# A change to a kernel

A Trainium2 kernel in Tile for eight cores. Each change is traced through the code before it is run; then its result is given, and at the end why.

## The inputs

From the reference program:

~~~python
kernel_name = 'mk_vit_tower_postln_d1_tok_img256_r4_fcc871'
~~~

The reference program's inputs, by name, type and shape, before any split over the cores:

~~~text
x: bfloat16 [8, 64, 128, 64]
L0_tok_W: bfloat16 [64, 1152]
L0_attn_Q: bfloat16 [8, 64, 64]
L0_attn_E: bfloat16 [8, 64, 64]
L0_ffn_Wr: bfloat16 [64, 8]
L0_ffn_br: bfloat16 [8]
L0_ffn_W1: bfloat16 [8, 64, 64]
L0_ffn_b1: bfloat16 [8, 64]
L0_ffn_g1: bfloat16 [8, 64]
L0_ffn_be1: bfloat16 [8, 64]
L0_ffn_m1: bfloat16 [8, 64]
L0_ffn_v1: bfloat16 [8, 64]
L0_ffn_W2: bfloat16 [8, 64, 64]
L0_ffn_b2: bfloat16 [8, 64]
L0_ffn_g2: bfloat16 [8, 64]
L0_ffn_be2: bfloat16 [8, 64]
L0_ffn_m2: bfloat16 [8, 64]
L0_ffn_v2: bfloat16 [8, 64]
L0_ffn_Wo: bfloat16 [8, 64, 64]
L0_ffn_bo: bfloat16 [8, 64]
~~~

## The kernel

This version passes the check below.

~~~python
import ml_dtypes
import numpy as np
from concourse import bass, mybir
from concourse.libnrt import PhysicalAddress, get_dma_mask_from_physical, logical_to_physical_core_id
BF = mybir.dt.bfloat16
F32 = mybir.dt.float32
AF = mybir.ActivationFunctionType
OP = mybir.AluOpType
ET = mybir.EngineType
AX = mybir.AxisListType
NARM = 512
LN_EPS = 1e-5
BN_EPS = 1e-3
def input_shard_spec():
    return {"x": (None, None, None, ("core_a", "core_b", "hbm"))}
def _consts():
    e64 = np.eye(64)
    half = np.arange(128) // 64
    same = (half[:, None] == half[None, :]).astype(np.float64)
    cen64 = e64 - 1.0 / 64
    f = np.concatenate([np.arange(9), np.arange(9)])
    p = np.arange(16)
    ang = 2 * np.pi * f[:, None] * p[None, :] / 16
    dft = np.where(np.arange(18)[:, None] < 9, np.cos(ang), -np.sin(ang)) / 4
    d4 = np.zeros((128, 64))
    for ob in range(4):
        d4[ob * 18 : ob * 18 + 18, ob * 16 : ob * 16 + 16] = dft
    ii = np.concatenate([e64, e64], axis=0)
    c1 = d4[:72]
    u = np.arange(128) % 64
    mask = (u[:, None] <= np.arange(64)[None, :]).astype(np.float64)
    em = np.zeros((128, 4, 8))
    for g in range(4):
        em[:64, g, 2 * g] = 1 / 64
        em[64:, g, 2 * g + 1] = 1 / 64
    cc = np.concatenate([cen64, cen64], 0)
    cm = np.zeros((128, 128))
    cm[:64, :64] = cen64
    cm[64:, 64:] = cen64
    c2 = np.concatenate([mask, cc / 2, same / 64, cc, em.reshape(128, 32), np.ones((128, 128)), cm], axis=1)
    mi = np.zeros((8, 128, 8, 128))
    for pid in range(8):
        mi[pid, :, :pid, :] = np.concatenate([ii, ii], 1)[:, None, :]
    b = lambda a: np.ascontiguousarray(a.astype(ml_dtypes.bfloat16))
    return b(c1), b(c2), b(mi.reshape(8, 128, 1024))
def kernel(tc, ins, outs):
    nc = tc.nc
    out = outs[0]
    G = [list(range(8))]
    c1_np, c2_np, mi_np = _consts()
    c1_d = nc.inline_tensor(c1_np, name="c_one")
    c2_d = nc.inline_tensor(c2_np, name="c_two")
    mi_d = nc.inline_tensor(mi_np, name="c_mi")
    with (
        tc.sbuf_pool(name="sb", bufs=1) as sb,
        tc.psum_pool(name="ps", bufs=8) as pp,
        tc.manual_schedule(engines={ET.PE, ET.DVE, ET.Activation, ET.SP}),
    ):
        cnt = [0]
        def T(shape, dt=BF, name=None):
            return sb.tile(shape, dt, name=name)
        def P(shape=(128, 512), dt=F32):
            cnt[0] += 1
            return pp.tile(list(shape), dt, name=f"ps{cnt[0]}", tag="ps")
        def mm(o, lhsT, rhs, start=True, stop=True, skip=True):
            return nc.tensor.matmul(o, lhsT=lhsT, rhs=rhs, start=start, stop=stop, skip_group_check=skip)
        def flat(ap):
            n = len(ap.shape) - 1
            names = " ".join("abcdef"[:n])
            return ap.rearrange(f"p {names} -> p ({names})")
        v, s, gps = nc.vector, nc.scalar, nc.gpsimd
        D, A = v.tensor_copy, s.copy
        H = [slice(0, 64), slice(64, 128)]
        w16 = T([72, 16, 64], name="w16")
        W = ins["L0_tok_W"].rearrange("(oo ob) (k c) -> (ob k) oo c", ob=4, k=18)
        xs = T([128, 4, 136, 8], name="xs")
        xin = ins["x"].rearrange("(b h) c t v -> b (h c) (t v)", h=2)
        d4 = T([72, 64], name="d4")
        qd = T([128, 8, 64], name="qd")
        q_in = ins["L0_attn_Q"].rearrange("h i j -> i h j")
        e_n = T([64, 8, 64], name="e_n")
        c2 = T([128, 608], name="c2")
        mi = T([128, 8, 128], name="mi")
        w1r = T([128, 8, 64], name="w1r")
        w1_in = ins["L0_ffn_W1"].rearrange("e d h -> d e h")
        w2b = T([128, 4, 128], name="w2b")
        w2_in = ins["L0_ffn_W2"].rearrange("(g e) h k -> e h g k", e=2)
        wo = T([128, 4, 64], name="wo")
        wr = T([128, 8], name="wr")
        br = T([1, 8], name="br")
        bo = T([128, 4, 64], name="bo")
        vec = T([8, 5, 128], name="vec")
        xl = lambda eng, b4: eng.dma_start(out=flat(xs[:, b4, 0:128, :]), in_=xin[b4])
        nc.sync.dma_start(out=w16[:], in_=W)
        s.dma_start(out=d4[:], in_=c1_d[:, :])
        xl(nc.sync, 0)
        xl(s, 1)
        xl(nc.sync, 2)
        xl(s, 3)
        s.preload_act_table_set("natural_log_exp_and_others")
        nc.sync.dma_start(out=vec[4:8, 4, :], in_=ins["L0_ffn_v2"].rearrange("(g e) h -> g (e h)", g=4))
        nc.sync.dma_start(out=qd[H[0]], in_=q_in)
        nc.sync.dma_start(out=qd[H[1]], in_=q_in)
        nc.sync.dma_start(out=c2[:], in_=c2_d[:, :])
        pid = nc.sync.partition_id()
        nc.sync.dma_start(out=mi[:].rearrange("p r m -> p (r m)"), in_=mi_d[bass.ds(pid, 1), :, :].rearrange("o p r -> (o p) r"))
        nc.sync.dma_start(out=e_n[:], in_=ins["L0_attn_E"].rearrange("h i j -> i h j"))
        one = T([128, 128], name="one")
        ident_t = T([128, 128], name="ident")
        dup_t = T([128, 2, 64], name="dup")
        gps.memset(one[:], 1.0)
        for h in range(2):
            gps.affine_select(dup_t[H[h]], one[H[h]].rearrange("p (a m) -> p a m", a=2), [[0, 2], [-1, 64]], OP.is_equal, 0.0, base=0, channel_multiplier=1)
        gps.affine_select(ident_t[:], one[:], [[-1, 128]], OP.is_equal, 0.0, base=0, channel_multiplier=1)
        dup, ident = flat(dup_t[:]), ident_t[:]
        dup_ii = dup_t[:, 0, :]
        mask, cen_h, ones, cen2 = c2[:, 0:64], c2[:, 64:128], c2[:, 128:256], c2[:, 256:320]
        emask = c2[:, 320:352].rearrange("p (g e) -> p g e", g=4)
        onesf = c2[:, 352:480]
        cenm = c2[:, 480:608].rearrange("p (h d) -> p h d", h=2)
        names = ["b1", "g1", "be1", "m1", "v1", "b2", "g2", "be2", "m2", "v2"]
        vl = lambda eng, i: eng.dma_start(out=vec[i // 5 * 4 : i // 5 * 4 + 4, i % 5, :], in_=ins["L0_ffn_" + names[i]].rearrange("(g e) h -> g (e h)", g=4))
        for i in (4, 1, 0, 3, 2, 5, 8, 7):
            vl(gps, i)
        vl(nc.sync, 6)
        evs = [T([128, 7, 256], name=f"ev2_{hf}") for hf in range(2)]
        warm = T([128, 128], name="warm")
        v.memset(warm[:], 0.0)
        eps_ln = T([128, 1], F32, name="eps_ln")
        v.memset(eps_ln[:], LN_EPS)
        eps_bn = T([128, 1], F32, name="eps_bn")
        v.memset(eps_bn[:], BN_EPS)
        v.memset(w2b[:], 0.0)
        g0b = T([128, 2, 2, 4, 2, 64], name="g0b")
        v.memset(g0b[:], 0.0)
        w1s = T([128, 2, 8, 64], name="w1s")
        v.memset(w1s[:], 0.0)
        nc.sync.dma_start(out=w1r[H[0]], in_=w1_in)
        nc.sync.dma_start(out=w1r[H[1]], in_=w1_in)
        nc.sync.dma_start(out=w2b[H[0], :, 0:64], in_=w2_in[0])
        nc.sync.dma_start(out=w2b[H[1], :, 64:128], in_=w2_in[1])
        nc.sync.dma_start(out=wo[:], in_=ins["L0_ffn_Wo"].rearrange("(g e) k d -> (e k) g d", e=2))
        def warmup(n, cols=512):
            wps = P()
            for _ in range(n):
                mm(wps[:, 0:cols], warm[:], warm[:, 0:1].to_broadcast([128, cols]))
        warmup(6)
        wt2 = T([128, 16, 16, 4], name="wt2")
        for ib in range(4):
            wp = P((128, 4, 64))
            for o in range(4):
                for d in range(2):
                    mm(wp[H[d], o, :], w16[:, ib * 4 + o, :], d4[:])
            (D if ib % 2 else A)(wt2[:, :, ib * 4 : ib * 4 + 4, :], wp[:].rearrange("c oo (ob p) -> c p oo ob", ob=4))
        warmup(1)
        z = T([128, 2, 4, 128], name="z")
        sn = T([128, 4, 2, 64], name="sn")
        st2 = T([128, 2, 4, 128], name="st2")
        def pad(b4):
            D(xs[:, b4, 128:136, :], xs[:, b4, 127:128, :].to_broadcast([128, 8, 8]))
        def conv(b4):
            zt = [P((128, 128)) for _ in range(2)]
            for q in range(8):
                for par in range(2):
                    p = 2 * q + par
                    for hf in range(2):
                        mm(zt[hf][H[par], :], flat(wt2[H[hf], p]), xs[H[hf], b4, p : p + 121 : 8, :].rearrange("p n v -> p v n"), start=q == 0, stop=q == 7)
            return zt
        def zevac(b4, zt):
            D(z[:, 0, b4, :], zt[0][:])
            A(z[:, 1, b4, :], zt[1][:])
        def dups(b4):
            dp = P((128, 2, 128))
            mm(dp[:], dup, z[:, :, b4, :])
            return dp
        def dups_evac(b4, dp, eng):
            eng(st2[:, :, b4, :], dp[:])
        def tokens(b4, sp):
            for hf in range(2):
                mm(sp[:, hf, b4 % 2], z[:, hf, b4, :], dup_ii, start=hf == 0 and b4 % 2 == 0)
        def tokens_evac(bp, sp):
            D(sn[:, 2 * bp : 2 * bp + 2].rearrange("p a h i -> p h a i"), sp[:])
        qs = T([128, 4, 2, 512], name="qs")
        def queries(bp, hq):
            qp = [P((128, 2, 256)) for _ in range(2)]
            for hf in range(2):
                for k in range(2):
                    hp = 2 * hq + k
                    mm(qp[hf][:, k], flat(qd[H[hf], 2 * hp : 2 * hp + 2, :]), flat(st2[H[hf], hf, 2 * bp : 2 * bp + 2, :]), start=k == 0)
            return qp
        def queries_evac(bp, hq, qp, engs):
            for hf in range(2):
                engs[hf](qs[:, 2 * hq : 2 * hq + 2, hf, bp * 256 : bp * 256 + 256], qp[hf][:])
        at = T([128, 2, 2, 2, 512], name="at")
        def scores(hf, bp):
            ab = [P((128, 2, 4, 64)) for _ in range(2)]
            for bb in range(2):
                for sub in range(2):
                    b4 = bp * 2 + bb
                    c0 = b4 * 128 + sub * 64
                    for h2 in range(2):
                        mm(ab[h2][H[sub], bb], st2[H[h2], hf, b4, sub * 64 : sub * 64 + 64], qs[H[h2], :, hf, c0 : c0 + 64], start=bb == 0)
            return ab
        def scores_evac(hf, bp, ab, pool):
            for h2 in range(2):
                dst = at[:, hf, bp, h2, :].rearrange("p (x t) -> p x t", t=64)
                mk = mask.unsqueeze(1).to_broadcast([128, 8, 64])
                if h2 == 1 and pool:
                    raw = T([128, 512], name=f"raw{hf}{bp}")
                    A(raw[:], flat(ab[h2][:]))
                    pool.tensor_tensor(dst, raw[:].rearrange("p (x t) -> p x t", t=64), mk, OP.mult)
                else:
                    v.tensor_tensor(dst, ab[h2][:].rearrange("p b h t -> p (b h) t"), mk, OP.mult)
        def scores_evac_split(hf, bp, ab):
            dst = [at[:, hf, bp, h2, :].rearrange("p (x t) -> p x t", t=64) for h2 in range(2)]
            mk = mask.unsqueeze(1).to_broadcast([128, 8, 64])
            raw = T([128, 512], name=f"raw{hf}{bp}")
            def second():
                v.tensor_tensor(dst[0], ab[0][:].rearrange("p b h t -> p (b h) t"), mk, OP.mult)
                v.tensor_tensor(dst[1], raw[:].rearrange("p (x t) -> p x t", t=64), mk, OP.mult)
            return lambda: A(raw[:], flat(ab[1][:])), second
        pad(0)
        zt0 = conv(0)
        pad(1)
        zt1 = conv(1)
        zevac(0, zt0)
        pad(2)
        zt2 = conv(2)
        zevac(1, zt1)
        dp0 = dups(0)
        dp1 = dups(1)
        pad(3)
        zt3 = conv(3)
        rsv = T([8, 128], F32, name="rsv")
        s.activation(rsv[:], vec[:, 4, :], AF.Ln, bias=eps_bn[0:8])
        s.activation(rsv[:], rsv[:], AF.Exp, scale=-0.5)
        dups_evac(0, dp0, D)
        dups_evac(1, dp1, A)
        zevac(2, zt2)
        sp0 = P((128, 2, 2, 64))
        tokens(0, sp0)
        tokens(1, sp0)
        dp2 = dups(2)
        sp1 = P((128, 2, 2, 64))
        tokens(2, sp1)
        zevac(3, zt3)
        q0 = queries(0, 0)
        tokens_evac(0, sp0)
        dups_evac(2, dp2, A)
        tokens(3, sp1)
        dp3 = dups(3)
        queries_evac(0, 0, q0, (A, A))
        tokens_evac(1, sp1)
        dups_evac(3, dp3, A)
        srow = T([8, 128], name="srow")
        v.tensor_tensor(srow[:], rsv[:], vec[:, 1, :], OP.mult)
        s_d = nc.dram_tensor("s_rows", [8, 128], BF)
        sbc = T([128, 2, 512], name="sbc")
        nc.sync.dma_start(out=s_d[:, :], in_=srow[:])
        nc.sync.dma_start(out=flat(sbc[:]), in_=s_d[:, :].rearrange("r h -> (r h)").unsqueeze(0).to_broadcast([128, 1024]))
        nc.sync.dma_start(out=wr[H[0], :], in_=ins["L0_ffn_Wr"][:, :])
        nc.sync.dma_start(out=wr[H[1], :], in_=ins["L0_ffn_Wr"][:, :])
        nc.sync.dma_start(out=br[:], in_=ins["L0_ffn_br"].rearrange("(o e) -> o e", o=1))
        for e in range(2):
            nc.sync.dma_start(out=bo[H[e]], in_=ins["L0_ffn_bo"].rearrange("(g e) d -> e g d", e=2)[e].unsqueeze(0).to_broadcast([64, 4, 64]))
        trow = T([8, 128], name="trow")
        tmp8 = T([8, 128], F32, name="tmp8")
        tv_ = T([128, 2, 4], F32, name="tv_")
        nt2 = T([128, 4], F32, name="nt2")
        gps.tensor_tensor(tmp8[:], vec[:, 0, :], vec[:, 3, :], OP.subtract)
        warmup(1, 256)
        gp = P((128, 4, 64))
        for b4 in range(4):
            for hf in range(2):
                mm(gp[H[hf], b4, :], sn[:, b4, hf, :], sn[:, b4, hf, :], start=b4 == 0)
        gc = T([128, 256], name="gc")
        D(gc[:], flat(gp[:]))
        q1 = queries(0, 1)
        queries_evac(0, 1, q1, (D, A))
        every = T([128, 8, 256], name="every")
        with tc.collective(replica_groups=G, shared_outs=[every[:]], sems=1, stream="gram") as cc:
            (recv,) = cc.sems
            cc.remote_dma_broadcast_einops(every[:], gc[:], remote_sem=recv, repeat="R p f -> S p R f")
            cc.wait_inc(recv, 16, acquire=[every[:]])
        gps.tensor_tensor(tmp8[:], tmp8[:], srow[:], OP.mult)
        gps.tensor_tensor(trow[:], tmp8[:], vec[:, 2, :], OP.add)
        q0 = queries(1, 0)
        q1 = queries(1, 1)
        ab00 = scores(0, 0)
        ab10 = scores(1, 0)
        queries_evac(1, 0, q0, (D, A))
        queries_evac(1, 1, q1, (D, A))
        ept = P((128, 264))
        ep = ept[:, 0:256].rearrange("p (h k) -> p h k", h=4)
        for hp in range(4):
            for h2 in range(2):
                mm(ep[H[h2], hp], e_n[:, 2 * hp + h2, :], cen2[0:64, :], start=hp == 0)
        mm(ept[:, 256:264], trow[:], ident[0:8, 0:8], start=False)
        gs = P((128, 2, 4, 64))
        for hf in range(2):
            for b4 in range(4):
                for h2 in range(2):
                    mm(gs[H[h2], hf, b4], sn[0:64, b4, hf, :], sn[0:64, b4, hf, :], start=b4 == 0 and hf == 0)
        ab01 = scores(0, 1)
        scores_evac(0, 0, ab00, gps)
        pf = [P((128, 4, 64)) for _ in range(2)]
        for r in range(8):
            for hf in range(2):
                mm(flat(pf[hf][:]), mi[H[hf], r, :], every[H[hf], r, :], start=r == 0, stop=r == 7)
        scores_evac(1, 0, ab10, v)
        ab11 = scores(1, 1)
        scores_evac(0, 1, ab01, gps)
        ab11a, ab11d = scores_evac_split(1, 1, ab11)
        og = T([128, 2, 256], name="og")
        A(flat(og[:]), flat(gs[:]))
        epair = T([128, 4, 64], name="epair")
        A(flat(tv_[:]), ept[:, 256:264])
        gps.tensor_scalar_mul(nt2[:], tv_[:, 1, :], -1.0)
        A(epair[:], ep)
        for k in range(2):
            if k == 1:
                ab11a()
            for h2 in range(2):
                A(g0b[H[h2], 0, k, :, h2, :], pf[k][H[h2]])
                v.tensor_tensor(g0b[H[h2], 1, 1 - k, :, h2, :], pf[1 - k][H[h2]], og[H[h2], 1 - k, :].rearrange("p (b j) -> p b j", b=4), OP.add)
        ab11d()
        wom = T([128, 4], F32, name="wom")
        bom = T([128, 4], F32, name="bom")
        woc = T([128, 4, 64], name="woc")
        rb = T([128, 4, 64], name="rb")
        rc = T([128, 4, 64], name="rc")
        def centre_a():
            v.tensor_reduce(wom[:], wo[:], AX.X, OP.add)
        def centre_b():
            v.tensor_reduce(bom[:], bo[:], AX.X, OP.add)
        def centre_c():
            v.scalar_tensor_tensor(woc[:], wom[:].unsqueeze(2).to_broadcast([128, 4, 64]), -1.0 / 64, wo[:], OP.mult, OP.add)
            v.scalar_tensor_tensor(rb[:], bom[:].unsqueeze(2).to_broadcast([128, 4, 64]), -1.0 / 64, bo[:], OP.mult, OP.add)
            v.scalar_tensor_tensor(rc[:], tv_[:, 1, :].unsqueeze(2).to_broadcast([128, 4, 64]), 64.0, woc[:], OP.mult, OP.mult)
            v.tensor_tensor(rc[:], rc[:], rb[:], OP.add)
        wr8 = T([128, 8], name="wr8")
        w2s = T([128, 4, 128], name="w2s")
        cvec = T([8, 2, 64], name="cvec")
        def ffn_params_c():
            cv = P((8, 2, 64))
            for hf in range(2):
                for g in range(4):
                    mm(cv[:, hf], emask[:, g, :], (rc if g in ((0, 1) if hf == 0 else (1, 3)) else rb)[:, g, :], start=hf == 0 and g == 0, stop=g == 3)
            return lambda: D(cvec[:], cv[:])
        for hf in range(2):
            gps.tensor_tensor(flat(w1s[H[hf], hf]), sbc[H[hf], 0, :], flat(w1r[H[hf]]), OP.mult)
        gps.tensor_tensor(flat(w2s[:]), sbc[:, 1, :], flat(w2b[:]), OP.mult)
        bt = T([128, 4, 2, 512], name="bt")
        h1 = T([128, 512], name="h1")
        def b_local(bp, hf):
            bk = [P((128, 2, 4, 64)) for _ in range(2)]
            for bb in range(2):
                for sub in range(2):
                    for h2 in range(2):
                        mm(bk[sub][H[h2], bb], sn[H[sub], bp * 2 + bb, hf, :], at[H[sub], hf, bp, h2, bb * 256 : bb * 256 + 256], start=bb == 0, stop=False)
            return bk
        def b_prefix(bp, hf, bk, sub):
            for bb in range(2):
                b4 = bp * 2 + bb
                c0 = b4 * 128 + sub * 64
                mm(bk[sub][:, bb], flat(g0b[:, sub, hf, b4]), qs[:, :, hf, c0 : c0 + 64], start=False)
        def b_evac(bp, hf, bk, sub, eng=None):
            dst = bt[:, :, hf, :].rearrange("p hp (b sb t) -> p sb b hp t", sb=2, b=4)[:, sub, bp * 2 : bp * 2 + 2]
            (eng or (A if sub == 0 else D))(dst, bk[sub][:])
        b0 = b_local(0, 0)
        b1 = b_local(0, 1)
        b_prefix(0, 0, b0, 0)
        b_evac(0, 0, b0, 0)
        b_prefix(0, 1, b1, 1)
        b_evac(0, 1, b1, 1, A)
        b_prefix(0, 0, b0, 1)
        b_evac(0, 0, b0, 1)
        b_prefix(0, 1, b1, 0)
        b_evac(0, 1, b1, 0)
        centre_a()
        def yproj(bp):
            c0 = bp * 256
            yp = P((128, 256))
            for hf in range(2):
                mm(yp[H[hf], :], cen_h, flat(st2[:, hf, bp * 2 : bp * 2 + 2, :]), start=True, stop=False)
            for hp in range(4):
                for hf in range(2):
                    mm(yp[H[hf], :], epair[:, hp, :], bt[:, hp, hf, c0 : c0 + 256], start=False, stop=hp == 3)
            return yp
        lnt = [[T([128, 256], dt, name=f"{n}{bp}") for n, dt in (("sq", BF), ("lv", F32), ("rs", F32))] for bp in range(2)]
        def ln_a(bp, yp):
            sq, lv, rs = lnt[bp]
            s.activation(sq[:], yp[:], AF.Square)
        def ln_m(bp):
            sq, lv, rs = lnt[bp]
            vp1 = P((128, 256))
            mm(vp1[:], ones, sq[:])
            return vp1
        def ln_b0(bp, vp1):
            sq, lv, rs = lnt[bp]
            s.activation(lv[:], vp1[:], AF.Ln, bias=eps_ln[:])
            s.activation(rs[:], lv[:], AF.Exp, scale=-0.5)
        def ln_b1(bp, yp):
            sq, lv, rs = lnt[bp]
            v.tensor_tensor(h1[:, bp * 256 : bp * 256 + 256], yp[:], rs[:], OP.mult)
        b0 = b_local(1, 0)
        b1 = b_local(1, 1)
        for hf, bk in ((0, b0), (1, b1)):
            for sub in (1, 0):
                b_prefix(1, hf, bk, sub)
                b_evac(1, hf, bk, sub)
        y0 = yproj(0)
        ln_a(0, y0)
        centre_b()
        centre_c()
        s.mul(wr8[:], wr[:], 0.125)
        y1 = yproj(1)
        ln_a(1, y1)
        vp0 = ln_m(0)
        vp1 = ln_m(1)
        ln_b0(0, vp0)
        ln_b1(0, y0)
        ln_b0(1, vp1)
        warmup(1)
        ffn_params_c()()
        ln_b1(1, y1)
        a1 = T([128, 2, 4, 512], name="a1")
        h2t = T([128, 2, 4, 512], name="h2t")
        def layer1(g, hf, eng):
            zp = P()
            mm(zp[:], flat(w1s[:, hf, 2 * g : 2 * g + 2, :]), h1[:])
            def evac():
                b1 = tv_[:, 0, g : g + 1]
                if eng is A:
                    s.activation(a1[:, hf, g, :], zp[:], AF.Relu, bias=b1)
                else:
                    v.tensor_scalar(a1[:, hf, g, :], zp[:], b1, 0.0, OP.add, OP.max)
            return evac
        def layer2(g, hf, alloc=P):
            zp = alloc()
            mm(zp[:], w2s[:, g, :], a1[:, hf, g, :])
            return zp
        t4 = lambda ap: ap.rearrange("p (b t) -> p b t", b=4)
        wb = lambda g: wbc[:, g, :].unsqueeze(1).to_broadcast([128, 4, 128])
        h2r = T([128, 2, 2, 512], name="h2r")
        def l2_relu(g, hf, zp):
            s.activation(h2r[:, hf, int(g != 2), :], zp[:], AF.Relu, bias=tv_[:, 1, g : g + 1])
        def l2_mul(g, hf, eng=v):
            eng.tensor_tensor(t4(h2t[:, hf, g, :]), t4(h2r[:, hf, int(g != 2), :]), wb(g), OP.mult)
        def l2_max(g, hf, zp):
            v.scalar_tensor_tensor(t4(h2t[:, hf, g, :]), t4(zp[:]), nt2[:, g : g + 1], wb(g), OP.max, OP.mult)
        def oproj_c(hf, yp):
            for l in range(4):
                for b in range(4):
                    nc.tensor.matmul(yp[b * 32 : b * 32 + 32, l * 64 : l * 64 + 64], lhsT=wtl[:, l, :], rhs=cvec[:, hf], start=l == 0, stop=False, skip_group_check=True, tile_position=(0, b * 32))
        def oproj_h(hf, yp):
            for l in range(4):
                mm(yp[:, l * 64 : l * 64 + 64], h1[:].rearrange("p (m l) -> p l m", l=4)[:, l, :], cenm[:, hf, :], start=False, stop=False)
        def oproj(hf, yp, gs_, last=False):
            for g in gs_:
                for l in range(4):
                    mm(yp[:, l * 64 : l * 64 + 64], h2t[:, hf, g, :].rearrange("p (m l) -> p l m", l=4)[:, l, :], woc[:, g, :], start=False, stop=last and g == gs_[-1])
        t64 = lambda ap: ap.rearrange("p (l d) -> p l d", l=4)
        l2t = [(T([128, 256], name=f"sq2_{hf}"), T([128, 4], F32, name=f"vs{hf}"), T([128, 4], F32, name=f"rs2_{hf}"), T([128, 256], name=f"o{hf}")) for hf in range(2)]
        def ln2_a0(hf, yp):
            sq, vs, rs, o = l2t[hf]
            s.activation(sq[:], yp[:], AF.Square)
        def ln2_a1(hf, yp):
            sq, vs, rs, o = l2t[hf]
            v.tensor_reduce(vs[:], t64(sq[:]), AX.X, OP.add)
        def ln2_b0(hf, yp):
            sq, vs, rs, o = l2t[hf]
            s.activation(vs[:], vs[:], AF.Ln, bias=eps_ln[:], scale=1.0 / 64)
            s.activation(rs[:], vs[:], AF.Exp, scale=-0.5)
        def ln2_b1(hf, yp):
            sq, vs, rs, o = l2t[hf]
            v.tensor_tensor(t64(o[:]), t64(yp[:]), rs[:].unsqueeze(2).to_broadcast([128, 4, 64]), OP.mult)
        gathered = []
        def phys(arm, rank):
            base = arm.logical - arm.logical % 8
            return logical_to_physical_core_id(base + rank, arm.node_id_4, trn_type="TRN2")
        def gather(hf):
            ev2 = evs[hf]
            o = l2t[hf][3]
            with tc.collective(replica_groups=G, shared_outs=[ev2[:]], sems=1, stream=f"out{hf}") as cc:
                (recv,) = cc.sems
                for arm in tc.SwitchCoreId([ET.Pool], n=NARM):
                    r = arm.logical % 8
                    dst = phys(arm, 0)
                    pa = PhysicalAddress.from_phys(dst, node_id=arm.node_id_4)
                    if r:
                        cc.remote_dma(
                            ev2[:, r - 1, :],
                            o[:],
                            remote_sem=recv,
                            pid=pa.pnc,
                            routing_id=pa.rid,
                            dma_engine_mask=get_dma_mask_from_physical(arm.pa.phys, dst),
                        )
                    else:
                        cc.wait_entry_barrier(synchronizes=[ev2[:]])
                        total = sum(bin(get_dma_mask_from_physical(phys(arm, k), dst)).count("1") for k in range(1, 8))
                        cc.wait_inc(recv, total, acquire=[ev2[:]])
            gathered.append(ev2)
        def half(k, pair, eng):
            zp = P((128, 2, 256))
            for i, (g, hf) in enumerate(pair):
                mm(zp[:, i], flat(w1s[:, hf, 2 * g : 2 * g + 2, :]), h1[:, k * 256 : k * 256 + 256], start=i == 0)
            def evac(i):
                g, hf = pair[i]
                dst, b1 = a1[:, hf, g, k * 256 : k * 256 + 256], tv_[:, 0, g : g + 1]
                if eng is A:
                    s.activation(dst, zp[:, i], AF.Relu, bias=b1)
                else:
                    v.tensor_scalar(dst, zp[:, i], b1, 0.0, OP.add, OP.max)
            return evac
        pair0, pair1 = ((3, 0), (2, 0)), ((1, 0), (0, 0))
        f0 = half(0, pair0, A)
        f0(0)
        f0(1)
        f1 = half(0, pair1, D)
        f1(0)
        lg = P((128, 8))
        mm(lg[:], onesf[0:1, :], br[:], start=True, stop=False)
        for b4 in range(4):
            mm(lg[:], h1[:, b4 * 128 : b4 * 128 + 128], wr8[:], start=False, stop=b4 == 3)
        nmx = T([128, 1], F32, name="nmx")
        v.tensor_reduce(nmx[:], lg[:], AX.X, OP.max, negate=True)
        f1(1)
        ex = T([128, 8], F32, name="ex")
        es = T([128, 1], F32, name="es")
        s.activation(ex[:], lg[:], AF.Exp, bias=nmx[:], accum_out=es[:])
        f0 = half(1, pair0, A)
        f1 = half(1, pair1, D)
        e01 = layer1(0, 1, A)
        e31 = layer1(3, 1, D)
        f0(0)
        f0(1)
        wx = T([128, 8], name="wx")
        ri = T([128, 1], F32, name="ri")
        v.reciprocal(ri[:], es[:])
        v.tensor_scalar(wx[:], ex[:], ri[:], None, OP.mult)
        f1(0)
        f1(1)
        e01()
        wtp = P((8, 4, 32))
        mm(wtp[:], wx[:], ident.rearrange("p (t l) -> p l t", l=4))
        wbp = P((128, 4, 128))
        for g in range(4):
            for e in range(2):
                mm(wbp[H[e], g, :], wx[:, 2 * g + e : 2 * g + e + 1].to_broadcast([128, 64]), ident, start=g == 0)
        z30 = layer2(3, 0)
        wtl = T([8, 4, 32], name="wtl")
        A(wtl[:], wtp[:])
        l2_relu(3, 0, z30)
        wbc = T([128, 4, 128], name="wbc")
        D(wbc[:], wbp[:])
        e31()
        z10 = layer2(1, 0)
        z20 = layer2(2, 0)
        l2_relu(2, 0, z20)
        e11 = layer1(1, 1, A)
        e11()
        z00 = layer2(0, 0)
        l2_mul(3, 0, gps)
        l2_mul(2, 0, gps)
        l2_max(1, 0, z10)
        e21 = layer1(2, 1, A)
        e21()
        z01 = layer2(0, 1)
        l2_max(0, 0, z00)
        l2_relu(0, 1, z01)
        yo0 = P((128, 256))
        oproj_c(0, yo0)
        oproj_h(0, yo0)
        z11 = layer2(1, 1)
        l2_max(1, 1, z11)
        z31 = layer2(3, 1)
        l2_max(3, 1, z31)
        z21 = layer2(2, 1)
        l2_relu(2, 1, z21)
        l2_mul(0, 1, gps)
        oproj(0, yo0, (1, 0, 3, 2), True)
        yo1 = P((128, 256))
        oproj_c(1, yo1)
        oproj_h(1, yo1)
        ln2_a0(0, yo0)
        ln2_a1(0, yo0)
        l2_mul(2, 1)
        oproj(1, yo1, (1, 3, 0, 2), True)
        ln2_b0(0, yo0)
        ln2_b1(0, yo0)
        gather(0)
        ln2_a0(1, yo1)
        ln2_a1(1, yo1)
        ln2_b0(1, yo1)
        ln2_b1(1, yo1)
        gather(1)
        ov = out.rearrange("(b f) (r th l) d -> f b th r (l d)", f=2, r=8, l=4)
        for arm in tc.SwitchCoreId([ET.SP], n=NARM):
            if arm.logical % 8 == 0:
                for hf in range(2):
                    for b in range(4):
                        nc.sync.dma_start(out=ov[hf, b, :, 0], in_=l2t[hf][3][b * 32 : b * 32 + 32, :])
                for hf in range(2):
                    for b in range(4):
                        nc.sync.dma_start(out=ov[hf, b, :, 1:8], in_=gathered[hf][b * 32 : b * 32 + 32, :, :])
~~~

## The check

Each version is built for the chip and then run in the instruction-level simulator with its race detector on. The run must end, and the outputs must be finite and agree with the reference within bounds. A version can fail by a data race, a semaphore race, a deadlock, NaN or inf, wrong values, a read of memory that it has not written, or a refusal by the build. The simulator fills memory that was never written with NaN and refuses most reads of bytes that still belong to an earlier tile. Tile gives a tile its slot at its first write; tiles of one tag take their slots in the order in which the code first writes them, while other ready work may be reordered; a deadlock over slots is found when the kernel is built.

## Change 1, to the kernel above

~~~diff
--- before.py
+++ after.py
@@ -597,11 +597,11 @@
         ln2_b1(1, yo1)
         gather(1)
         ov = out.rearrange("(b f) (r th l) d -> f b th r (l d)", f=2, r=8, l=4)
-        for arm in tc.SwitchCoreId([ET.SP], n=NARM):
+        queues = (nc.sync, nc.scalar)
+        for arm in tc.SwitchCoreId([ET.SP, ET.Activation], n=NARM):
             if arm.logical % 8 == 0:
                 for hf in range(2):
-                    for b in range(4):
-                        nc.sync.dma_start(out=ov[hf, b, :, 0], in_=l2t[hf][3][b * 32 : b * 32 + 32, :])
+                    queues[hf].dma_start(out=ov[hf, :, :, 0], in_=l2t[hf][3][:])
                 for hf in range(2):
                     for b in range(4):
-                        nc.sync.dma_start(out=ov[hf, b, :, 1:8], in_=gathered[hf][b * 32 : b * 32 + 32, :, :])
+                        queues[b % 2].dma_start(out=ov[hf, b, :, 1:8], in_=gathered[hf][b * 32 : b * 32 + 32, :, :])
~~~

### Trace

1. The hunk, line by line.
 - `queues = (nc.sync, nc.scalar)` is a new Python tuple.
 - `tc.SwitchCoreId([ET.SP, ET.Activation], n=NARM)` adds the Activation queue to the final switch.
 - Eight stores of one `b` each become two: `ov[hf, :, :, 0]` from `l2t[hf][3][:]`, the first on SP and the second on ACT.
 - The eight stores from `gathered` keep their operands, with odd `b` moved to ACT.
 - No tile, PSUM tag or named semaphore is added.

2. Legality of the queues. `manual_schedule(engines={ET.PE, ET.DVE, ET.Activation, ET.SP})` already names Activation, and `s.dma_start(out=d4[:], ...)` already issues DMAs from it. The Trainium skill's DMA page makes SP and ACT the two HWDGE engines. These stores neither cast nor transpose; `o` is created by `T([128, 256], name=f"o{hf}")`, bf16, as before, so the move to ACT changes no dtype relation. This closes.

3. Who writes the sources? `o0` and `o1` come from `ln2_b1`: `v.tensor_tensor(t64(o[:]), ...)` on VectorE, before each `gather(hf)`. ACT now reads `o1` by DMA and must wait for VectorE; `ev2_0` and `ev2_1` are filled remotely and acquired by Pool at `cc.wait_inc(recv, total, acquire=[ev2[:]])`. Tile derives these dependencies from tile accesses, on ACT as it did on SP. The last ACT compute, `ln2_b0(1, yo1)`, precedes the switch, so an ACT wait holds back no producer: VectorE's `ln2_b1(1, yo1)` needs only `rs`, already issued on ACT, and Pool needs `o1`. No cycle.

4. Do the two queues overlap in DRAM? `ov` is f, b, th, r, (l d). Own stores hit r = 0; gathered stores hit r = 1 to 7. `hf` picks f, and each gathered store picks one b. For hf=0, b=0 goes to SP and b=1 to ACT; for hf=1, b=3, the last, goes to ACT. Every output element is named once. Completion order between the queues does not matter, since no store reads another's result.

5. Coverage of values. Formerly partition b*32+th of `o` went to `ov[hf, b, th, 0]`. If the new pair is walked in flat order, the destination visits b outermost, then th, giving row b*32+th as well. The values would agree.

6. The shapes of the replaced store. Destination: `ov[hf, :, :, 0]` drops f and r and leaves b, th, (l d) = [4, 32, 256]. Source: `l2t[hf][3][:]` = [128, 256]. Three dims against two, 32768 elements each. Can the destination merge to [128, 256]? Row stride for th is 4*64 = 256 elements; one sequence has 8*32*4 = 1024 tokens, so b steps 2*1024*64 = 131072, while 32 th rows cover 8192. Not mergeable into one stride.

7. Does the builder take unequal shapes? The printed DMAs are informative. `mi[:].rearrange("p r m -> p (r m)")` is flattened to meet `(o p) r`; `flat(sbc[:])` meets a broadcast [128, 1024]; `flat(xs[:, b4, 0:128, :])` meets `(t v)`; `br` is given a leading dim to meet [1, 8]. Each would be needless if equal element counts sufficed. The unchanged gathered store pairs [32, 7, 256] with [32, 7, 256], and the removed store paired [32, 256] with [32, 256]. The new store is the only local DMA with unequal shapes. The Trainium skill does not say what the builder demands here.

8. If the builder instead balances the two patterns, the source partition dim might split to 4 by 32. The DMA page warns that an SBUF pattern whose non-leading dim steps partitions mis-addresses on the chip. Leaving the source as [128, 256] against a three-dim DRAM side would avoid that. The printed lines do not show which lowering applies, so this stays a second risk.

9. Remaining place: the engine count for the merged store would be set by slowest dims 4 and 128, giving k = 4. That costs speed only, and 32 or so rows per engine is far below the descriptor limit.

10. Weighing. Queue choice, ordering and coverage close. The riskiest access is `queues[hf].dma_start(out=ov[hf, :, :, 0], in_=l2t[hf][3][:])`: [4, 32, 256] against [128, 256]. The care that every passing DMA takes to equalise shapes points to a shape check that refuses it at build, ahead of any run. That check itself is not printed, so a pass remains quite possible. Forecast: refusal by the build.

Verdict before the run: the build refuses it (chance of passing: 42 in 100).

### Result

The version passed the check.

## Why change 1 passed

A near version read memory that it had not written, or went out of bounds:

~~~text
concourse.bass_interp.WorkerFailure: Worker process crashed during simulation: 1 (exit code 1)
Worker 1 raised ValueError: o0_720: access pattern [[8192, 4], [1, 8192]] at element offset 0, with 2-byte elements, spans bytes [0, 16384) of each partition, counted from the tensor's first byte there, but the tensor's bytes there are [0, 512). On trn2 a run past the end does not wrap into the next partition: it lands on whatever is allocated after the tensor in the same one. Keep the access inside the tensor, or allocate one tensor that covers the whole range
~~~

From that version to this one:

~~~diff
--- before.py
+++ after.py
@@ -602,5 +602,5 @@
             if arm.logical % 8 == 0:
                 for hf in range(2):
-                    queues[hf].dma_start(out=ov[hf, :, :, 0], in_=l2t[hf][3][:].rearrange("(b t) f -> b t f", b=4))
+                    queues[hf].dma_start(out=ov[hf, :, :, 0], in_=l2t[hf][3][:])
                 for hf in range(2):
                     for b in range(4):
~~~

The riskiest line is `queues[hf].dma_start(out=ov[hf, :, :, 0], in_=l2t[hf][3][:])`. It holds because the source stays `l2t[hf][3][:]`, [128, 256] with the 128 partitions in its leading dim, while only the DRAM side is three-dimensional, [4, 32, 256]. Both sides have 32768 elements, and `(b th)` in flat order gives source row b*32+th, the row that the removed per-`b` stores used.

The near version wrote `.rearrange("(b t) f -> b t f", b=4)` on the SBUF side. Its message reports `[[8192, 4], [1, 8192]]`: dim 0 has four entries, each 32 rows (32*256 = 8192 elements), and the rest runs for 8192 elements, or 16384 bytes, in one partition where the tensor has 512. The rule is in the message and in the Trainium skill's DMA page: the partition comes from dim 0 alone, and a run past the end does not wrap.

The queue move is safe too. SP and ACT stores write disjoint parts of `ov`. Reads of `ev2` on either queue come after `cc.wait_inc(recv, total, acquire=[ev2[:]])`, which runs nothing itself but makes this core's later reads of that buffer wait for the count.

On a chip. No chip run of this version is shown, and a pass in the simulator leaves that open.

The trace in hindsight. Step 7 went wrong: "Each would be needless if equal element counts sufficed". It read a builder rule from the style of other DMAs, though an author may flatten operands for other reasons, and step 10 raised that to a refusal. The result shows that this builder accepts [4, 32, 256] against [128, 256]. The printed DMAs hold no counterexample, but nothing printed states a shape check either. Step 6 had the equal count of 32768 and step 5 the matching order, and those facts favoured a pass.

Step 8 had the real hazard: a split of the source's partition dim. It left it open as a possible lowering, although the source operand as written keeps dim 0 at 128 partitions; of the two versions run, the fault came only in the near version, whose code asks for the split. Steps 2, 4, 5 and 6 stand on recount: 2*1024*64 = 131072 and 32*256 = 8192. Step 3 reaches the right end, but "acquired by Pool" is false: this `cc.wait_inc` executes nothing on Pool, and it is the later reads of `ev2`, here the stores on SP and ACT, that wait for the count. Its "needs only `rs`" also leaves out `yo1`, which `ln2_b1(1, yo1)` reads from PSUM; TensorE writes that, so there is still no cycle. The k = 4 of step 9 assumes that the instruction carries the dims as written; that form is not printed.

To carry over. When per-block stores whose blocks are ranges of partitions, as here, are merged into one DMA, check that the SBUF operand keeps its partitions in dim 0 and put the block dim on the DRAM side only; then compare element count and walk order. Differing shapes alone did not cause a refusal here.
